# A change to a kernel

A Trainium2 kernel in Tile for eight cores. Each change is traced through the code before it is run; then its result is given, and at the end why.

## The inputs

From the reference program:

~~~python
kernel_name = 'mk_seq_postln_d1_jaxref_r4_2a0948'
_drawn_inputs = setup_float32
def setup_float32(seed: int=0):
    np.random.seed(seed)
    _w = jnp.asarray
    def _L0_attn_setup():
        import jax, jax.numpy as jnp
        import numpy as np
        N_EMBD = 256
        N_HEAD = 16
        HEAD_DIM = N_EMBD // N_HEAD
        ROPE_BASE = 10000.0
        def _apply_rotary(x, cos, sin):
            x1, x2 = (x[..., 0::2], x[..., 1::2])
            return jnp.concatenate([x1 * cos - x2 * sin, x1 * sin + x2 * cos], axis=-1)
        key = jax.random.key(0)
        k1, k2, k3, k4 = jax.random.split(key, 4)
        B, T, C = (4, 256, N_EMBD)
        x = jax.random.normal(k1, (B, T, C), dtype=jnp.float32)
        Wqkv = jax.random.normal(k2, (C, 3 * C), dtype=jnp.float32) * (1.0 / np.sqrt(C))
        Wproj = jax.random.normal(k3, (C, C), dtype=jnp.float32) * (1.0 / np.sqrt(C))
        cascade_w = jnp.ones((N_HEAD - 1,), dtype=jnp.float32) * 0.1
        return {'x': x, 'Wqkv': Wqkv, 'Wproj': Wproj, 'cascade_w': cascade_w}
    _L0_attn_in = _L0_attn_setup()
    def _L0_ffn_setup():
        import jax, jax.numpy as jnp
        import numpy as np
        B, S, H, I, E = (2, 1024, 256, 128, 8)
        key = jax.random.key(0)
        ks = jax.random.split(key, 5)
        scale_h = 1.0 / np.sqrt(H)
        scale_i = 1.0 / np.sqrt(I)
        return {'hidden_states': jax.random.normal(ks[0], (B, S, H), dtype=jnp.float32), 'gate_w': jax.random.normal(ks[1], (E, H), dtype=jnp.float32) * scale_h, 'w_gate': jax.random.normal(ks[2], (E, I, H), dtype=jnp.float32) * scale_h, 'w_up': jax.random.normal(ks[3], (E, I, H), dtype=jnp.float32) * scale_h, 'w_down': jax.random.normal(ks[4], (E, H, I), dtype=jnp.float32) * scale_i}
    _L0_ffn_in = _L0_ffn_setup()
    _d = {'L0_attn_x': _L0_attn_in['x'], 'L0_attn_Wqkv': _L0_attn_in['Wqkv'], 'L0_attn_Wproj': _L0_attn_in['Wproj'], 'L0_attn_cascade_w': _L0_attn_in['cascade_w'], 'L0_ffn_gate_w': _L0_ffn_in['gate_w'], 'L0_ffn_w_gate': _L0_ffn_in['w_gate'], 'L0_ffn_w_up': _L0_ffn_in['w_up'], 'L0_ffn_w_down': _L0_ffn_in['w_down']}
    _x0 = _d['L0_attn_x']
    _d['L0_attn_x'] = jax.random.normal(jax.random.fold_in(jax.random.key(0), 1), (16, 1024, 256), dtype=_x0.dtype)
    del _x0
    return _d
def setup_float32(seed=0):
    import zlib
    import numpy as np
    out = dict(_drawn_inputs(seed))
    spreads = {'L0_attn_cascade_w': (0.10000000149011612, 0.2)}
    factors = {}
    for name, (base, spread) in spreads.items():
        noise = np.random.default_rng([zlib.crc32(name.encode()), seed]).standard_normal(out[name].shape)
        drawn = base * np.exp(spread * noise) if base else spread * noise
        out[name] = jnp.asarray(drawn.astype(out[name].dtype))
    for name, factor in factors.items():
        out[name] = (out[name] * factor).astype(out[name].dtype)
    return out
def setup_inputs():
    return {k: jnp.asarray(v).astype(jnp.bfloat16) for k, v in setup_float32(0).items()}
~~~

## The kernel

This version passes the check below.

~~~python
import numpy as np
import ml_dtypes
import concourse.bass as bass
import concourse.tile as tile
from concourse.kernels.custom_comms.operand import get_peer_info
from concourse.libnrt import ArmIdentity
from concourse import mybir
BF = mybir.dt.bfloat16
F32 = mybir.dt.float32
ACT = mybir.ActivationFunctionType
ALU = mybir.AluOpType
AX = mybir.AxisListType
PSUM = bass.MemoryType.PSUM
_BY_LOGICAL = {a.logical: a for a in (ArmIdentity(k, n=128) for k in range(128))}
T = 1024
H = 16
NB = 2
NT = 16
NE = 8
OFF = {0: 0, 1: 1024, 7: 1920, 2: 2048, 6: 2816, 3: 3072, 5: 3712, 4: 4096}
EW = 4608
UNITS = [
    (0, 1024, [(0, 0, 512), (0, 512, 512)]),
    (1024, 1024, [(1, 0, 512), (1, 512, 384), (7, 0, 128)]),
    (2048, 1024, [(2, 0, 512), (2, 512, 256), (6, 0, 256)]),
    (3072, 1024, [(3, 0, 512), (3, 512, 128), (5, 0, 384)]),
    (4096, 512, [(4, 0, 512)]),
]
def input_shard_spec():
    return {"L0_attn_x": (("core_a", "core_b", "hbm"), None, None)}
def _tables():
    import jax.numpy as jnp
    inv = 1.0 / 10000.0 ** (jnp.arange(0, 16, 2, dtype=jnp.float32) / 16)
    t = jnp.arange(T, dtype=jnp.float32)
    tab = np.zeros((4, 4, 4, 8, T), np.float32)
    for h in range(H):
        fr = jnp.outer(t, inv * (10000.0 ** (h / H)))
        c = np.asarray(jnp.cos(fr)).T
        s = np.asarray(jnp.sin(fr)).T
        i, g = divmod(h, 4)
        tab[i, g, 0], tab[i, g, 1], tab[i, g, 2], tab[i, g, 3] = c, s, -s, c
    return np.ascontiguousarray(tab.reshape(4, 128, T).transpose(1, 0, 2))
def _consts():
    ident = np.eye(128, dtype=np.float32)
    p = np.arange(128)
    g, r, j = p // 32, (p // 8) % 4, p % 8
    R = (
        (g[:, None] == g[None, :])
        & (j[:, None] == j[None, :])
        & (r[:, None] % 2 == r[None, :] % 2)
    ).astype(np.float32)
    gm = (g[:, None] == np.arange(4)[None, :]).astype(np.float32)
    rank = np.tile((8 - np.arange(8))[None, :], (128, 1)).astype(np.float32)
    return np.concatenate([ident, R, gm, rank], axis=1)
def kernel(tc, ins, outs):
    nc = tc.nc
    x, wqkv, wproj, cw = ins["L0_attn_x"], ins["L0_attn_Wqkv"], ins["L0_attn_Wproj"], ins["L0_attn_cascade_w"]
    gate_w, w_gate, w_up, w_down = ins["L0_ffn_gate_w"], ins["L0_ffn_w_gate"], ins["L0_ffn_w_up"], ins["L0_ffn_w_down"]
    out = outs[0]
    tab_d = nc.inline_tensor(_tables().reshape(128, 4 * T), name="ropetab")
    con_d = nc.inline_tensor(_consts(), name="consts")
    from contextlib import ExitStack
    es = ExitStack()
    cst = es.enter_context(tc.tile_pool(name="cst", bufs=1))
    x_tok = cst.tile([128, NT, 256], BF, name="x_tok")
    attn = cst.tile([128, NT, 256], BF, name="attn")
    ident = cst.tile([128, 128], BF, name="ident")
    graw = cst.tile([8, 256], BF, name="graw")
    grawf = cst.tile([8, 256], F32, name="grawf")
    sel = cst.tile([8, NE, 128], BF, name="sel")
    Rm = cst.tile([128, 128], BF, name="Rm")
    con = cst.tile([128, 128 + 128 + 4 + 8], F32, name="con")
    gmask = con[:, 256:260]
    rank = con[:, 260:268]
    wp_sb = cst.tile([128, 2, 256], BF, name="wp_sb")
    gwT = cst.tile([128, 2, NE], BF, name="gwT")
    wgT = cst.tile([128, 2, NE, 128], BF, name="wgT")
    wuT = cst.tile([128, 2, NE, 128], BF, name="wuT")
    wdT = cst.tile([128, NE, 256], BF, name="wdT")
    wb = cst.tile([128, 16], F32, name="wb")
    xT = cst.tile([128, 2, NB * T], BF, name="xT")
    nc.sync.dma_start_transpose(out=xT[:, 0, 0:T], in_=x[0, :, 0:128])
    nc.sync.dma_start_transpose(out=xT[:, 1, 0:T], in_=x[0, :, 128:256])
    ps = ExitStack()
    ps_s = ps.enter_context(tc.tile_pool(name="ps_s", bufs=3, space=PSUM))
    ps_p = ps.enter_context(tc.tile_pool(name="ps_p", bufs=1, space=PSUM))
    ps_g = ps.enter_context(tc.tile_pool(name="ps_g", bufs=1, space=PSUM))
    sa = es.enter_context(tc.tile_pool(name="sa", bufs=2))
    x1 = [cst.tile([128, 4, 256], F32, name=f"x1_{c}") for c in range(4)]
    xsT = [cst.tile([128, 2, 512], BF, name=f"xsT{c}") for c in range(4)]
    nmT = [cst.tile([8, 512], BF, name=f"nmT{c}") for c in range(4)]
    def S32(shape):
        n = int(np.prod(shape))
        t_ = ps_s.tile([128, T], F32, name="S")[:, 0:n]
        return t_ if len(shape) == 1 else t_.rearrange("p (a c) -> p a c", a=shape[0])
    def S16():
        return ps_s.tile([128, 8, 128], BF, name="S")[:]
    def norm_coeffs(mv, k):
        vt = sa.tile([128, 8], F32, name="vt")[:, 0:k]
        it = sa.tile([128, 8], mybir.dt.int32, name="it")[:, 0:k]
        r = sa.tile([128, 8], F32, name="r")[:, 0:k]
        t_ = sa.tile([128, 8], F32, name="t_")[:, 0:k]
        nm = sa.tile([128, 8], F32, name="nm")[:, 0:k]
        nc.vector.tensor_scalar(vt, mv[:, 0:k, 1], 1e-5, None, ALU.add)
        nc.vector.tensor_scalar(it, vt.bitcast(mybir.dt.int32), 1, None, ALU.logical_shift_right)
        nc.vector.tensor_scalar(it, it, -1, 0x5F3759DF, ALU.mult, ALU.add)
        y0 = it.bitcast(F32)
        for _ in range(3):
            nc.vector.tensor_tensor(t_, y0, y0, ALU.mult)
            nc.vector.scalar_tensor_tensor(t_, t_, -0.5, vt, ALU.mult, ALU.mult)
            nc.vector.scalar_tensor_tensor(r, t_, 1.5, y0, ALU.add, ALU.mult)
            y0 = r
        nc.vector.scalar_tensor_tensor(nm, mv[:, 0:k, 0], -1.0, r, ALU.mult, ALU.mult)
        return r, nm
    def stage_a(c):
        y = x1[c][:]
        st6 = sa.tile([128, 4, 6], F32, name="st6")
        mv = sa.tile([128, 4, 2], F32, name="mv")
        pa = S16()
        for m in range(4):
            for kc in range(2):
                nc.tensor.transpose(pa[:, kc * 4 + m, :], attn[:, c * 4 + m, kc * 128 : (kc + 1) * 128], ident[:])
        aT = sa.tile([128, 8, 128], BF, name="aT")
        nc.scalar.copy(aT[:], pa)
        yield
        pb = S32([4, 256])
        for m in range(4):
            for kc in range(2):
                nc.tensor.matmul(pb[:, m, :], aT[:, kc * 4 + m, :], wp_sb[:, kc, :], start=kc == 0, stop=kc == 1)
        nc.vector.tensor_tensor(y, pb, x_tok[:, c * 4 : c * 4 + 4, :], ALU.add)
        for m in range(4):
            nc.vector.bn_stats(st6[:, m, :], y[:, m, :])
            nc.vector.bn_aggr(mv[:, m, :], st6[:, m, :])
        r, nm = norm_coeffs(mv, 4)
        hl = sa.tile([128, 2, 4, 256], BF, name="hl")
        for m in range(4):
            nc.scalar.activation(y[:, m, :], y[:, m, :], ACT.Identity, bias=nm[:, m : m + 1], scale=r[:, m : m + 1])
            nc.gpsimd.tensor_copy(hl[:, 0, m, :], y[:, m, :])
            nc.vector.tensor_tensor(hl[:, 1, m, :], y[:, m, :], hl[:, 0, m, :], ALU.subtract)
        yield
        xf = sa.tile([128, 2, 8, 128], BF, name="xf")
        for d in range(2):
            pc = S16()
            for m in range(4):
                for kc in range(2):
                    nc.tensor.transpose(pc[:, kc * 4 + m, :], hl[:, d, m, kc * 128 : (kc + 1) * 128], ident[:])
            if d:
                nc.vector.tensor_copy(xf[:, d, :, :], pc)
            else:
                nc.scalar.copy(xf[:, d, :, :], pc)
        yield
        pd = ps_g.tile([128, 512], F32, name="gps")
        for m in range(4):
            for n, (d, kc) in enumerate(((0, 0), (0, 1), (1, 0), (1, 1))):
                nc.tensor.matmul(
                    pd[:, m * 8 : m * 8 + 8], xf[:, d, kc * 4 + m, :], gwT[:, kc, :], start=n == 0, stop=n == 3
                )
        lg = pd[:, 0:32].rearrange("p (n e) -> p n e", n=4)
        mx = sa.tile([128, 4], F32, name="mx")
        m1 = sa.tile([128, 4, NE], F32, name="m1")
        m2 = sa.tile([128, 4], F32, name="m2")
        rw = sa.tile([128, 4], F32, name="rw")
        nm_ = sa.tile([128, 4, NE], BF, name="nm_")
        nc.vector.tensor_reduce(mx[:], lg, AX.X, ALU.max)
        nc.scalar.activation(rw[:], mx[:], ACT.Tanh, scale=0.5)
        nc.vector.tensor_tensor(m1[:], lg, mx[:].unsqueeze(2).broadcast_to([128, 4, NE]), ALU.is_equal)
        nc.vector.tensor_scalar(rw[:], rw[:], 0.5, 0.5, ALU.mult, ALU.add)
        xs = sa.tile([128, 4, 256], BF, name="xs")
        for m in range(4):
            eng = nc.gpsimd if m % 2 else nc.vector
            eng.tensor_scalar(xs[:, m, :], y[:, m, :], rw[:, m : m + 1], 1.0, ALU.mult, ALU.mult)
        nc.vector.tensor_tensor(m1[:], m1[:], rank.unsqueeze(1).broadcast_to([128, 4, NE]), ALU.mult)
        nc.vector.tensor_reduce(m2[:], m1[:], AX.X, ALU.max)
        nc.vector.tensor_tensor(nm_[:], m1[:], m2[:].unsqueeze(2).broadcast_to([128, 4, NE]), ALU.not_equal)
        yield
        pa2 = S16()
        for m in range(4):
            for kc in range(2):
                nc.tensor.transpose(pa2[:, kc * 4 + m, :], xs[:, m, kc * 128 : (kc + 1) * 128], ident[:])
        nc.scalar.copy(xsT[c][:].rearrange("p k (m c) -> p (k m) c", m=4), pa2)
        pk = ps_g.tile([128, 1024], BF, name="gps")
        for m in range(4):
            nc.tensor.transpose(pk[0:8, m * 128 : (m + 1) * 128], nm_[:, m, :], ident[:])
        nc.vector.tensor_copy(nmT[c][:], pk[0:8, 0:512])
        yield
    def step(*gens):
        for g in gens:
            next(g, None)
    ga = [stage_a(c) for c in range(4)]
    with ExitStack() as at:
        ap = at.enter_context(tc.tile_pool(name="ap", bufs=1))
        ep = at.enter_context(tc.tile_pool(name="ep", bufs=4))
        e2p = at.enter_context(tc.tile_pool(name="e2p", bufs=3))
        wk = at.enter_context(tc.tile_pool(name="wk", bufs=3))
        qkp = at.enter_context(tc.tile_pool(name="qkp", bufs=4))
        tbp = at.enter_context(tc.tile_pool(name="tbp", bufs=2))
        kpp = at.enter_context(tc.tile_pool(name="kpp", bufs=1))
        kp = at.enter_context(tc.tile_pool(name="kp", bufs=3))
        wq_sb = ap.tile([128, 2, 768], BF, name="wq_sb")
        warr = ap.tile([128, 2, 2, 4, 128], BF, name="warr")
        qkt = {}
        def alloc(kind, i, b):
            key = (kind, i, b)
            if key not in qkt:
                qkt[key] = qkp.tile([128, T], BF, name=kind)
            return qkt[key]
        tabs = {}
        def load_tab(i, eng):
            tabs[i] = tbp.tile([128, T], F32, name="tab")
            eng.dma_start(out=tabs[i][:], in_=tab_d[:, i * T : (i + 1) * T])
        v_sb = ap.tile([128, H, NT, 17], BF, name="v_sb")
        expb = [ap.tile([128, 8], F32, name=f"expb{b}") for b in range(NB)]
        wtmp = ap.tile([128, 16], BF, name="wtmp")
        for qk in (1, 0):
            for kc in range(2):
                nc.scalar.dma_start(
                    out=wq_sb[:, kc, qk * 256 : (qk + 1) * 256],
                    in_=wqkv[kc * 128 : (kc + 1) * 128, qk * 256 : (qk + 1) * 256],
                )
        nc.gpsimd.dma_start(out=con[:], in_=con_d[:, :])
        load_tab(0, nc.scalar)
        nc.scalar.dma_start(
            out=wq_sb[:, :, 512:768], in_=wqkv[:, 512:768].rearrange("(k p) c -> p k c", p=128)
        )
        nc.sync.dma_start_transpose(out=xT[:, 0, T : 2 * T], in_=x[1, :, 0:128])
        nc.sync.dma_start_transpose(out=xT[:, 1, T : 2 * T], in_=x[1, :, 128:256])
        load_tab(1, nc.gpsimd)
        nc.gpsimd.dma_start(out=wtmp[:, 0:15], in_=cw[:].unsqueeze(0).broadcast_to([128, 15]))
        nc.gpsimd.dma_start(out=wp_sb[:], in_=wproj[:, :].rearrange("(k p) c -> p k c", p=128))
        nc.gpsimd.dma_start(out=graw[:], in_=gate_w[:, :])
        for b in range(NB):
            nc.gpsimd.dma_start(out=x_tok[:, b * 8 : b * 8 + 8, :], in_=x[b].rearrange("(n p) c -> p n c", p=128))
        for kc in range(2):
            for wsrc, wdst in ((w_gate, wgT), (w_up, wuT)):
                nc.sync.dma_start_transpose(
                    out=wdst[:, kc, :, :].rearrange("p e i -> p (e i)"),
                    in_=wsrc[:, :, kc * 128 : (kc + 1) * 128].rearrange("e i c -> (e i) c"),
                )
        nc.sync.dma_start_transpose(
            out=wdT[:].rearrange("p e c -> p (e c)"), in_=w_down[:, :, :].rearrange("e c i -> (e c) i")
        )
        nc.vector.tensor_copy(Rm[:], con[:, 128:256])
        nc.vector.tensor_copy(ident[:], con[:, 0:128])
        nc.gpsimd.memset(v_sb[:, :, :, 16:17], 1.0)
        nc.gpsimd.memset(sel[:], 0.0)
        nc.gpsimd.affine_select(
            out=sel[:], in_=sel[:], pattern=[[-1, NE], [0, 128]], compare_op=ALU.not_equal, fill=-1e30, base=0, channel_multiplier=1
        )
        nc.vector.tensor_scalar(wb[:, 0:15], wtmp[:, 0:15], 1.0 / T, None, ALU.mult)
        nc.vector.tensor_copy(grawf[:], graw[:])
        for kc in range(2):
            pz = ps_g.tile([128, 512], F32, name="gps")
            nc.tensor.transpose(pz[:, 0:8], grawf[:, kc * 128 : (kc + 1) * 128], con[0:8, 0:8])
            nc.vector.tensor_copy(gwT[:, kc, :], pz[:, 0:8])
        for qk in (1, 0):
            for kc in range(2):
                for d in range(2):
                    src = wq_sb[:, kc, qk * 256 : (qk + 1) * 256].rearrange("p (h j r) -> p h r j", j=8, r=2)
                    dst = warr[:, qk, kc, :, :].rearrange("p i (g r d j) -> p (i g) r d j", g=4, r=2, d=2)[:, :, :, d, :]
                    eng = nc.gpsimd if d else nc.vector
                    eng.tensor_copy(dst, src)
        def qk_mm(qk, i, b):
            ps = ps_s.tile([128, T], F32, name="S")
            for half in range(2):
                for kc in range(2):
                    nc.tensor.matmul(
                        ps[:, half * 512 : (half + 1) * 512],
                        warr[:, qk, kc, i, :],
                        xT[:, kc, b * T + half * 512 : b * T + (half + 1) * 512],
                        start=kc == 0,
                        stop=kc == 1,
                    )
            return ps
        def projq(i, b):
            ps = qk_mm(0, i, b)
            nc.vector.tensor_tensor(alloc("qP", i, b)[:], ps[:], tabs[i][:], ALU.mult)
        kprods = {}
        def projk1(i, b):
            ps = qk_mm(1, i, b)
            kprod = kpp.tile([128, T], BF, name="kprod")
            nc.vector.tensor_tensor(kprod[:], ps[:], tabs[i][:], ALU.mult)
            kprods[(i, b)] = kprod
        def projk2(i, b):
            kprod = kprods.pop((i, b))
            ps2 = ps_s.tile([128, T], F32, name="S")
            for half in range(2):
                sl = slice(half * 512, (half + 1) * 512)
                nc.tensor.matmul(ps2[:, sl], Rm[:], kprod[:, sl], start=True, stop=True)
            nc.vector.tensor_copy(alloc("kR", i, b)[:], ps2[:])
        def vproj(b, q):
            ps = ps_s.tile([128, T], F32, name="S")
            for m in range(4):
                n = b * 8 + q * 4 + m
                for kc in range(2):
                    nc.tensor.matmul(
                        ps[:, m * 256 : (m + 1) * 256],
                        xT[:, kc, n * 128 : (n + 1) * 128],
                        wq_sb[:, kc, 512:768],
                        start=kc == 0,
                        stop=kc == 1,
                    )
            n0 = b * 8 + q * 4
            nc.vector.tensor_copy(
                v_sb[:, :, n0 : n0 + 4, 0:16],
                ps[:].rearrange("p (m h d) -> p h m d", m=4, h=16),
            )
        def kmask(h, b):
            i, g = divmod(h, 4)
            km = kp.tile([128, T], BF, name="km")
            nc.gpsimd.tensor_scalar(km[:], alloc("kR", i, b)[:], gmask[:, g : g + 1], 1.0, ALU.mult, ALU.mult)
            return km
        def unit(h, b, km, E, u):
            i = h // 4
            off, w, parts = UNITS[u]
            ps = ps_s.tile([128, T], F32, name="S")
            c = 0
            for j, t0, n in parts:
                q0 = 128 * j + t0
                nc.tensor.matmul(
                    ps[:, c : c + n], km[:, j * 128 : (j + 1) * 128], qkt[("qP", i, b)][:, q0 : q0 + n], start=True, stop=True
                )
                c += n
            nc.scalar.activation(E[:, off : off + w], ps[:, 0:w], ACT.Exp, scale=0.25)
        def diag(E):
            d0 = E[:, 0:4224].rearrange("p (a b) -> p a b", b=128)[:, 0:33:8, :]
            d1 = E[:, 1920 : 1920 + 1920].rearrange("p (a b) -> p a b", b=128)[:, 0:15:7, :]
            for dd, na in ((d0, 5), (d1, 3)):
                nc.gpsimd.affine_select(
                    out=dd, in_=dd, pattern=[[0, na], [1, 128]], compare_op=ALU.is_ge, fill=0.0, base=0, channel_multiplier=-1
                )
        def trans(E):
            E2 = e2p.tile([128, EW // 128, 128], BF, name="E2")
            nc.sync.dma_start_transpose(out=E2[:], in_=E[:])
            return E2
        def chain_pv(h, b, E):
            if h == 0:
                vp = v_sb[:, h, b * 8 : (b + 1) * 8, :]
            else:
                vpt = wk.tile([128, 8, 17], BF, name="vpt")
                nc.vector.tensor_tensor(
                    vpt[:], v_sb[:, h, b * 8 : (b + 1) * 8, :], expb[b][:].unsqueeze(2).broadcast_to([128, 8, 17]), ALU.mult
                )
                vp = vpt[:]
            pv = ps_p.tile([128, 512], F32, name="pv")
            pvv = pv[:, 0:136].rearrange("p (a d) -> p a d", d=17)
            for tb in range(8):
                for j in range(tb + 1):
                    o = OFF[j] + (tb - j) * 128
                    nc.tensor.matmul(pvv[:, tb, :], E[:, o : o + 128], vp[:, j, :], start=j == 0, stop=j == tb)
            r32 = wk.tile([128, 8], F32, name="r32")
            nc.vector.reciprocal(r32[:], pvv[:, :, 16])
            rb = None
            if h < H - 1:
                rb = wk.tile([128, 8], BF, name="rb")
                nc.vector.tensor_copy(rb[:], r32[:])
            nc.vector.tensor_tensor(
                attn[:, b * 8 : (b + 1) * 8, h * 16 : (h + 1) * 16],
                pvv[:, :, 0:16],
                r32[:].unsqueeze(2).broadcast_to([128, 8, 16]),
                ALU.mult,
            )
            return rb
        def chain_g(h, b, E2, rb):
            gps = ps_g.tile([128, 512], F32, name="gps")
            for j in range(8):
                for tb in range(j, 8):
                    nc.tensor.matmul(
                        gps[:, j : j + 1], E2[:, OFF[j] // 128 + tb - j, :], rb[:, tb : tb + 1], start=tb == j, stop=tb == 7
                    )
            if h == 0:
                return gps[:, 0:8]
            gt = wk.tile([128, 8], F32, name="gt")
            nc.vector.tensor_tensor(gt[:], gps[:, 0:8], expb[b][:], ALU.mult)
            return gt[:]
        def chain_x(h, b, src):
            nc.scalar.activation(expb[b][:], src, ACT.Exp, scale=wb[:, h : h + 1])
        for b in range(NB):
            projk1(0, b)
            projq(0, b)
            projk2(0, b)
            vproj(b, 0)
            vproj(b, 1)
        LEAD = 3
        order = [(h, 0) for h in range(LEAD)]
        for h in range(H - LEAD):
            order += [(h, 1), (h + LEAD, 0)]
        order += [(h, 1) for h in range(H - LEAD, H)]
        NK = len(order)
        pos = {it: k for k, it in enumerate(order)}
        LOOK = 3
        fillers = {}
        for i in range(1, 4):
            for b in range(NB):
                k0 = pos[(4 * i, b)]
                for n, f in enumerate((projk1, projk2, projq)):
                    fillers.setdefault(k0 - 6 + 2 * n, []).append(
                        lambda f=f, i=i, b=b: f(i, b)
                    )
        chains = {}
        for k, (h, b) in enumerate(order):
            kc = k + (LOOK if h < H - 1 else 2)
            kc = max(kc, pos[(h - 1, b)] + LOOK + 1) if h == H - 1 else kc
            chains.setdefault(kc, []).append((h, b))
        a_from = max(k for k, v in chains.items() if (H - 1, 0) in v)
        st = {}
        kms = {0: kmask(*order[0])}
        for k in range(max(chains) + 1):
            As = chains.get(k, [])
            if k < NK:
                h, b = order[k]
                if k in (1, 12):
                    load_tab(2 if k == 1 else 3, nc.gpsimd)
                km = kms.pop(k)
                E = ep.tile([128, EW], BF, name="E")
                unit(h, b, km, E, 0)
            rbs = [chain_pv(A[0], A[1], st[A][0]) for A in As]
            if k < NK:
                unit(h, b, km, E, 1)
                unit(h, b, km, E, 2)
                for f in fillers.get(k, []):
                    f()
                if k + 1 < NK:
                    kms[k + 1] = kmask(*order[k + 1])
                unit(h, b, km, E, 3)
            srcs = [chain_g(A[0], A[1], st[A][1], rb) if A[0] < H - 1 else None for A, rb in zip(As, rbs)]
            if k < NK:
                unit(h, b, km, E, 4)
            for A, src in zip(As, srcs):
                if src is not None:
                    chain_x(A[0], A[1], src)
            if k < NK:
                diag(E)
                st[(h, b)] = (E, trans(E) if h < H - 1 else None)
            if k > a_from:
                step(ga[0], ga[1])
    groups = [list(range(8))]
    with ExitStack() as t1:
        tp = t1.enter_context(tc.tile_pool(name="tp", bufs=1))
        wt = t1.enter_context(tc.tile_pool(name="wt", bufs=2))
        every = tp.tile([128, 7, NT, 256], BF, name="every")
        outt = [tp.tile([128, 4, 256], BF, name=f"outt{c}") for c in range(4)]
        def moe(c):
            hh = wt.tile([128, NE, 512], BF, name="hh")
            for e in range(NE):
                gu = S32([2, 512])
                nc.tensor.matmul(gu[:, 0, :], sel[:, e, :], nmT[c][:], start=True, stop=False)
                for kc in range(2):
                    nc.tensor.matmul(gu[:, 0, :], wgT[:, kc, e, :], xsT[c][:, kc, :], start=False, stop=kc == 1)
                for kc in range(2):
                    nc.tensor.matmul(gu[:, 1, :], wuT[:, kc, e, :], xsT[c][:, kc, :], start=kc == 0, stop=kc == 1)
                sg = wt.tile([128, 512], BF, name="sg")
                nc.scalar.activation(sg[:], gu[:, 0, :], ACT.Silu)
                nc.vector.tensor_tensor(hh[:, e, :], gu[:, 1, :], sg[:], ALU.mult)
                yield
            pd = S32([4, 256])
            z = wt.tile([128, 4, 256], F32, name="z")
            st6 = wt.tile([128, 4, 6], F32, name="st6b")
            mv = wt.tile([128, 4, 2], F32, name="mvb")
            for m in range(4):
                for e in range(NE):
                    nc.tensor.matmul(
                        pd[:, m, :], hh[:, e, m * 128 : (m + 1) * 128], wdT[:, e, :], start=e == 0, stop=e == NE - 1
                    )
            for m in range(4):
                nc.vector.tensor_tensor(z[:, m, :], pd[:, m, :], x1[c][:, m, :], ALU.add)
                nc.vector.bn_stats(st6[:, m, :], z[:, m, :])
                nc.vector.bn_aggr(mv[:, m, :], st6[:, m, :])
            r, nm = norm_coeffs(mv, 4)
            for m in range(4):
                nc.scalar.activation(outt[c][:, m, :], z[:, m, :], ACT.Identity, bias=nm[:, m : m + 1], scale=r[:, m : m + 1])
            yield
        ENG = mybir.EngineType
        with tc.collective(
            replica_groups=groups, shared_outs=[every[:]], sems=4, alternate_barrier_sems=True
        ) as cc:
            def send(c):
                for arm in tc.SwitchCoreId([ENG.Pool, ENG.SP], n=128):
                    rk = arm.logical % 8
                    base = arm.logical - rk
                    if rk:
                        p = get_peer_info(arm.pa, _BY_LOGICAL[base].pa)
                        cc.remote_dma(
                            every[:, rk - 1, c * 4 : c * 4 + 4, :].rearrange("p n c -> p (n c)"),
                            outt[c][:].rearrange("p n c -> p (n c)"),
                            remote_sem=cc.sems[c],
                            pid=p.peer_pid,
                            routing_id=p.peer_routing_id,
                            dma_engine_mask=p.peer_dma_mask,
                        )
                    else:
                        if c == 0:
                            cc.wait_entry_barrier(synchronizes=[every[:]])
                        inc = sum(
                            bin(get_peer_info(_BY_LOGICAL[base + q].pa, arm.pa).peer_dma_mask).count("1")
                            for q in range(1, 8)
                        )
                        cc.wait_inc(cc.sems[c], inc, acquire=[every[:, :, c * 4 : c * 4 + 4, :]])
                        for q in range(8):
                            src = outt[c][:] if q == 0 else every[:, q - 1, c * 4 : c * 4 + 4, :]
                            nc.sync.dma_start(
                                out=out[2 * q + c // 2, (c % 2) * 512 : (c % 2) * 512 + 512, :].rearrange(
                                    "(n p) c -> p n c", p=128
                                ),
                                in_=src,
                            )
            while next(ga[0], 1) is None:
                step(ga[1])
            m0 = moe(0)
            for _ in range(5):
                step(m0, ga[2], ga[3])
                step(m0)
            send(0)
            for c in range(1, 4):
                for _ in moe(c):
                    pass
                send(c)
    ps.close()
    es.close()
~~~

## The check

Each version is built for the chip and then run in the instruction-level simulator with its race detector on. The run must end, and the outputs must be finite and agree with the reference within bounds. A version can fail by a data race, a semaphore race, a deadlock, NaN or inf, wrong values, a read of memory that it has not written, or a refusal by the build. The simulator fills memory that was never written with NaN and refuses most reads of bytes that still belong to an earlier tile. Tile gives a tile its slot at its first write; tiles of one tag take their slots in the order in which the code first writes them, while other ready work may be reordered; a deadlock over slots is found when the kernel is built. The race detector takes semaphore waits and drains, with what follows from them, as order. Queue order serves between TensorE's matmuls and transposes, except in the row-tile case below; on another engine it does not order a compute instruction's write after an earlier compute instruction's read, whatever the distance. It also counts as data races, when nothing orders them, two engines on one PSUM bank and 32-partition quadrant, reads included; two matmuls from different row tiles of one tiling mode into one bank and quadrant; and two Pool instructions in which different Q7 cores both read or both write the same 16 partitions, the cores being counted from each operand's start partition. A wait on an engine's compute instruction covers its earlier compute instructions. Most reads of SBUF or PSUM bytes last written under another tensor's name are refused, padding included.

## Change 1, to the kernel above

~~~diff
--- before.py
+++ after.py
@@ -105,7 +105,7 @@
         nc.vector.tensor_scalar(it, vt.bitcast(mybir.dt.int32), 1, None, ALU.logical_shift_right)
         nc.vector.tensor_scalar(it, it, -1, 0x5F3759DF, ALU.mult, ALU.add)
         y0 = it.bitcast(F32)
-        for _ in range(3):
+        for _ in range(2):
             nc.vector.tensor_tensor(t_, y0, y0, ALU.mult)
             nc.vector.scalar_tensor_tensor(t_, t_, -0.5, vt, ALU.mult, ALU.mult)
             nc.vector.scalar_tensor_tensor(r, t_, 1.5, y0, ALU.add, ALU.mult)
@@ -211,54 +211,53 @@
         v_sb = ap.tile([128, H, NT, 17], BF, name="v_sb")
         expb = [ap.tile([128, 8], F32, name=f"expb{b}") for b in range(NB)]
         wtmp = ap.tile([128, 16], BF, name="wtmp")
-        for qk in (1, 0):
-            for kc in range(2):
-                nc.scalar.dma_start(
-                    out=wq_sb[:, kc, qk * 256 : (qk + 1) * 256],
-                    in_=wqkv[kc * 128 : (kc + 1) * 128, qk * 256 : (qk + 1) * 256],
-                )
         nc.gpsimd.dma_start(out=con[:], in_=con_d[:, :])
+        for kc in range(2):
+            nc.scalar.dma_start(out=wq_sb[:, kc, 256:512], in_=wqkv[kc * 128 : (kc + 1) * 128, 256:512])
         load_tab(0, nc.scalar)
+        nc.scalar.dma_start(out=wq_sb[:, :, 0:256], in_=wqkv[:, 0:256].rearrange("(k p) c -> p k c", p=128))
+        nc.sync.dma_start_transpose(out=xT[:, 0, T : 2 * T], in_=x[1, :, 0:128])
+        nc.sync.dma_start_transpose(out=xT[:, 1, T : 2 * T], in_=x[1, :, 128:256])
         nc.scalar.dma_start(
             out=wq_sb[:, :, 512:768], in_=wqkv[:, 512:768].rearrange("(k p) c -> p k c", p=128)
         )
-        nc.sync.dma_start_transpose(out=xT[:, 0, T : 2 * T], in_=x[1, :, 0:128])
-        nc.sync.dma_start_transpose(out=xT[:, 1, T : 2 * T], in_=x[1, :, 128:256])
-        load_tab(1, nc.gpsimd)
-        nc.gpsimd.dma_start(out=wtmp[:, 0:15], in_=cw[:].unsqueeze(0).broadcast_to([128, 15]))
-        nc.gpsimd.dma_start(out=wp_sb[:], in_=wproj[:, :].rearrange("(k p) c -> p k c", p=128))
-        nc.gpsimd.dma_start(out=graw[:], in_=gate_w[:, :])
-        for b in range(NB):
-            nc.gpsimd.dma_start(out=x_tok[:, b * 8 : b * 8 + 8, :], in_=x[b].rearrange("(n p) c -> p n c", p=128))
-        for kc in range(2):
-            for wsrc, wdst in ((w_gate, wgT), (w_up, wuT)):
-                nc.sync.dma_start_transpose(
-                    out=wdst[:, kc, :, :].rearrange("p e i -> p (e i)"),
-                    in_=wsrc[:, :, kc * 128 : (kc + 1) * 128].rearrange("e i c -> (e i) c"),
-                )
-        nc.sync.dma_start_transpose(
-            out=wdT[:].rearrange("p e c -> p (e c)"), in_=w_down[:, :, :].rearrange("e c i -> (e c) i")
-        )
-        nc.vector.tensor_copy(Rm[:], con[:, 128:256])
-        nc.vector.tensor_copy(ident[:], con[:, 0:128])
-        nc.gpsimd.memset(v_sb[:, :, :, 16:17], 1.0)
-        nc.gpsimd.memset(sel[:], 0.0)
-        nc.gpsimd.affine_select(
-            out=sel[:], in_=sel[:], pattern=[[-1, NE], [0, 128]], compare_op=ALU.not_equal, fill=-1e30, base=0, channel_multiplier=1
-        )
-        nc.vector.tensor_scalar(wb[:, 0:15], wtmp[:, 0:15], 1.0 / T, None, ALU.mult)
-        nc.vector.tensor_copy(grawf[:], graw[:])
-        for kc in range(2):
-            pz = ps_g.tile([128, 512], F32, name="gps")
-            nc.tensor.transpose(pz[:, 0:8], grawf[:, kc * 128 : (kc + 1) * 128], con[0:8, 0:8])
-            nc.vector.tensor_copy(gwT[:, kc, :], pz[:, 0:8])
         for qk in (1, 0):
             for kc in range(2):
                 for d in range(2):
                     src = wq_sb[:, kc, qk * 256 : (qk + 1) * 256].rearrange("p (h j r) -> p h r j", j=8, r=2)
                     dst = warr[:, qk, kc, :, :].rearrange("p i (g r d j) -> p (i g) r d j", g=4, r=2, d=2)[:, :, :, d, :]
-                    eng = nc.gpsimd if d else nc.vector
-                    eng.tensor_copy(dst, src)
+                    nc.vector.tensor_copy(dst, src)
+            if qk:
+                nc.vector.tensor_copy(Rm[:], con[:, 128:256])
+        def late_setup():
+            nc.gpsimd.memset(v_sb[:, :, :, 16:17], 1.0)
+            nc.vector.tensor_copy(ident[:], con[:, 0:128])
+            load_tab(1, nc.gpsimd)
+            nc.gpsimd.dma_start(out=wtmp[:, 0:15], in_=cw[:].unsqueeze(0).broadcast_to([128, 15]))
+            nc.vector.tensor_scalar(wb[:, 0:15], wtmp[:, 0:15], 1.0 / T, None, ALU.mult)
+        def later_setup():
+            nc.gpsimd.dma_start(out=wp_sb[:], in_=wproj[:, :].rearrange("(k p) c -> p k c", p=128))
+            nc.gpsimd.dma_start(out=graw[:], in_=gate_w[:, :])
+            for b in range(NB):
+                nc.gpsimd.dma_start(out=x_tok[:, b * 8 : b * 8 + 8, :], in_=x[b].rearrange("(n p) c -> p n c", p=128))
+            for kc in range(2):
+                for wsrc, wdst in ((w_gate, wgT), (w_up, wuT)):
+                    nc.sync.dma_start_transpose(
+                        out=wdst[:, kc, :, :].rearrange("p e i -> p (e i)"),
+                        in_=wsrc[:, :, kc * 128 : (kc + 1) * 128].rearrange("e i c -> (e i) c"),
+                    )
+            nc.sync.dma_start_transpose(
+                out=wdT[:].rearrange("p e c -> p (e c)"), in_=w_down[:, :, :].rearrange("e c i -> (e c) i")
+            )
+            nc.gpsimd.memset(sel[:], 0.0)
+            nc.gpsimd.affine_select(
+                out=sel[:], in_=sel[:], pattern=[[-1, NE], [0, 128]], compare_op=ALU.not_equal, fill=-1e30, base=0, channel_multiplier=1
+            )
+            nc.vector.tensor_copy(grawf[:], graw[:])
+            for kc in range(2):
+                pz = ps_g.tile([128, 512], F32, name="gps")
+                nc.tensor.transpose(pz[:, 0:8], grawf[:, kc * 128 : (kc + 1) * 128], con[0:8, 0:8])
+                nc.vector.tensor_copy(gwT[:, kc, :], pz[:, 0:8])
         def qk_mm(qk, i, b):
             ps = ps_s.tile([128, T], F32, name="S")
             for half in range(2):
@@ -374,12 +373,24 @@
             return gt[:]
         def chain_x(h, b, src):
             nc.scalar.activation(expb[b][:], src, ACT.Exp, scale=wb[:, h : h + 1])
-        for b in range(NB):
-            projk1(0, b)
-            projq(0, b)
-            projk2(0, b)
-            vproj(b, 0)
-            vproj(b, 1)
+        def first_proj(qk, half):
+            sl = slice(half * 512, (half + 1) * 512)
+            ps = ps_s.tile([128, T], F32, name="S")[:, 0:512]
+            for kc in range(2):
+                nc.tensor.matmul(ps, warr[:, qk, kc, 0, :], xT[:, kc, sl], start=kc == 0, stop=kc == 1)
+            if qk == 0:
+                nc.vector.tensor_tensor(alloc("qP", 0, 0)[:, sl], ps, tabs[0][:, sl], ALU.mult)
+                return
+            if half == 0:
+                kprods[(0, 0)] = kpp.tile([128, T], BF, name="kprod")
+            nc.vector.tensor_tensor(kprods[(0, 0)][:, sl], ps, tabs[0][:, sl], ALU.mult)
+            ps2 = ps_s.tile([128, T], F32, name="S")[:, 0:512]
+            nc.tensor.matmul(ps2, Rm[:], kprods[(0, 0)][:, sl], start=True, stop=True)
+            nc.scalar.copy(alloc("kR", 0, 0)[:, sl], ps2)
+        first_proj(1, 0)
+        first_proj(1, 1)
+        first_proj(0, 0)
+        first_proj(0, 1)
         LEAD = 3
         order = [(h, 0) for h in range(LEAD)]
         for h in range(H - LEAD):
@@ -393,9 +404,21 @@
             for b in range(NB):
                 k0 = pos[(4 * i, b)]
                 for n, f in enumerate((projk1, projk2, projq)):
-                    fillers.setdefault(k0 - 6 + 2 * n, []).append(
+                    fillers.setdefault(k0 - 6 + 2 * n + (b == 0 and i == 1), []).append(
                         lambda f=f, i=i, b=b: f(i, b)
                     )
+        for k0, f in (
+            (0, late_setup),
+            (0, lambda: vproj(0, 0)),
+            (0, lambda: vproj(0, 1)),
+            (1, lambda: projk1(0, 1)),
+            (1, lambda: projk2(0, 1)),
+            (1, lambda: projq(0, 1)),
+            (2, later_setup),
+            (2, lambda: vproj(1, 0)),
+            (3, lambda: vproj(1, 1)),
+        ):
+            fillers.setdefault(k0, []).append(f)
         chains = {}
         for k, (h, b) in enumerate(order):
             kc = k + (LOOK if h < H - 1 else 2)
@@ -408,8 +431,8 @@
             As = chains.get(k, [])
             if k < NK:
                 h, b = order[k]
-                if k in (1, 12):
-                    load_tab(2 if k == 1 else 3, nc.gpsimd)
+                if k in (4, 12):
+                    load_tab(2 if k == 4 else 3, nc.gpsimd)
                 km = kms.pop(k)
                 E = ep.tile([128, EW], BF, name="E")
                 unit(h, b, km, E, 0)
@@ -439,7 +462,7 @@
         wt = t1.enter_context(tc.tile_pool(name="wt", bufs=2))
         every = tp.tile([128, 7, NT, 256], BF, name="every")
         outt = [tp.tile([128, 4, 256], BF, name=f"outt{c}") for c in range(4)]
-        def moe(c):
+        def moe(c, parts=((0, 4),)):
             hh = wt.tile([128, NE, 512], BF, name="hh")
             for e in range(NE):
                 gu = S32([2, 512])
@@ -453,52 +476,57 @@
                 nc.vector.tensor_tensor(hh[:, e, :], gu[:, 1, :], sg[:], ALU.mult)
                 yield
             pd = S32([4, 256])
-            z = wt.tile([128, 4, 256], F32, name="z")
-            st6 = wt.tile([128, 4, 6], F32, name="st6b")
-            mv = wt.tile([128, 4, 2], F32, name="mvb")
             for m in range(4):
                 for e in range(NE):
                     nc.tensor.matmul(
                         pd[:, m, :], hh[:, e, m * 128 : (m + 1) * 128], wdT[:, e, :], start=e == 0, stop=e == NE - 1
                     )
-            for m in range(4):
-                nc.vector.tensor_tensor(z[:, m, :], pd[:, m, :], x1[c][:, m, :], ALU.add)
-                nc.vector.bn_stats(st6[:, m, :], z[:, m, :])
-                nc.vector.bn_aggr(mv[:, m, :], st6[:, m, :])
-            r, nm = norm_coeffs(mv, 4)
-            for m in range(4):
-                nc.scalar.activation(outt[c][:, m, :], z[:, m, :], ACT.Identity, bias=nm[:, m : m + 1], scale=r[:, m : m + 1])
+            for m0, m1_ in parts:
+                k = m1_ - m0
+                z = wt.tile([128, 4, 256], F32, name="z")[:, 0:k, :]
+                st6 = wt.tile([128, 4, 6], F32, name="st6b")
+                mv = wt.tile([128, 4, 2], F32, name="mvb")
+                nc.vector.tensor_tensor(z, pd[:, m0:m1_, :], x1[c][:, m0:m1_, :], ALU.add)
+                for m in range(k):
+                    nc.vector.bn_stats(st6[:, m, :], z[:, m, :])
+                    nc.vector.bn_aggr(mv[:, m, :], st6[:, m, :])
+                r, nm = norm_coeffs(mv, k)
+                for m in range(k):
+                    nc.scalar.activation(
+                        outt[c][:, m0 + m, :], z[:, m, :], ACT.Identity, bias=nm[:, m : m + 1], scale=r[:, m : m + 1]
+                    )
             yield
         ENG = mybir.EngineType
         with tc.collective(
-            replica_groups=groups, shared_outs=[every[:]], sems=4, alternate_barrier_sems=True
+            replica_groups=groups, shared_outs=[every[:]], sems=5, alternate_barrier_sems=True
         ) as cc:
-            def send(c):
+            def send(c, si, m0=0, m1_=4):
                 for arm in tc.SwitchCoreId([ENG.Pool, ENG.SP], n=128):
                     rk = arm.logical % 8
                     base = arm.logical - rk
                     if rk:
                         p = get_peer_info(arm.pa, _BY_LOGICAL[base].pa)
                         cc.remote_dma(
-                            every[:, rk - 1, c * 4 : c * 4 + 4, :].rearrange("p n c -> p (n c)"),
-                            outt[c][:].rearrange("p n c -> p (n c)"),
-                            remote_sem=cc.sems[c],
+                            every[:, rk - 1, c * 4 + m0 : c * 4 + m1_, :].rearrange("p n c -> p (n c)"),
+                            outt[c][:, m0:m1_, :].rearrange("p n c -> p (n c)"),
+                            remote_sem=cc.sems[si],
                             pid=p.peer_pid,
                             routing_id=p.peer_routing_id,
                             dma_engine_mask=p.peer_dma_mask,
                         )
                     else:
-                        if c == 0:
+                        if si == 0:
                             cc.wait_entry_barrier(synchronizes=[every[:]])
                         inc = sum(
                             bin(get_peer_info(_BY_LOGICAL[base + q].pa, arm.pa).peer_dma_mask).count("1")
                             for q in range(1, 8)
                         )
-                        cc.wait_inc(cc.sems[c], inc, acquire=[every[:, :, c * 4 : c * 4 + 4, :]])
+                        cc.wait_inc(cc.sems[si], inc, acquire=[every[:, :, c * 4 + m0 : c * 4 + m1_, :]])
                         for q in range(8):
-                            src = outt[c][:] if q == 0 else every[:, q - 1, c * 4 : c * 4 + 4, :]
+                            src = outt[c][:, m0:m1_, :] if q == 0 else every[:, q - 1, c * 4 + m0 : c * 4 + m1_, :]
+                            t0 = (c % 2) * 512
                             nc.sync.dma_start(
-                                out=out[2 * q + c // 2, (c % 2) * 512 : (c % 2) * 512 + 512, :].rearrange(
+                                out=out[2 * q + c // 2, t0 + m0 * 128 : t0 + m1_ * 128, :].rearrange(
                                     "(n p) c -> p n c", p=128
                                 ),
                                 in_=src,
@@ -509,10 +537,14 @@
             for _ in range(5):
                 step(m0, ga[2], ga[3])
                 step(m0)
-            send(0)
-            for c in range(1, 4):
+            send(0, 0)
+            for c in range(1, 3):
                 for _ in moe(c):
                     pass
-                send(c)
+                send(c, c)
+            for _ in moe(3, ((0, 2), (2, 4))):
+                pass
+            send(3, 3, 0, 2)
+            send(3, 4, 2, 4)
     ps.close()
     es.close()
~~~

### Trace

1. The diff, hunk by hunk.
 - `norm_coeffs`: Newton loop goes from 3 to 2 trips; touches `t_`, `r`.
 - Setup: `wq_sb` loads reordered; the `warr` copies all go to VectorE; most of the remaining setup moves into `late_setup` and `later_setup`.
 - `first_proj` replaces the block that did projections and `vproj` for both batches; tags `S` (ps_s, 3 slots), `kprod` (kpp), `kR`, `qP`.
 - Fillers: the (i=1, b=0) entries shift by one; nine extra entries at k = 0 to 3.
 - `load_tab(2)` moves from k=1 to k=4; tag `tab`, 2 slots.
 - `moe`: the epilogue runs over `parts`; one z add per part.
 - Collective: `sems=5`; `send` takes `si`, `m0`, `m1_`.
 - Final loop: chunk 3 is sent in two halves on sems 3 and 4.

2. Newton trips. The seed `0x5F3759DF` has relative error about 3.4e-2 before a step, roughly 1.8e-3 after one and about 5e-6 after two. Outputs are bf16, with spacing near 4e-3 relative. `y0 = r` still runs before `nm` reads `r`. Argmax routing sees one positive scale per row change by 5e-6, which keeps the order. This closes.

3. Setup loads. `wq_sb[:, kc, 256:512]` for both kc, `wq_sb[:, :, 0:256]` and `wq_sb[:, :, 512:768]` together cover all 768 columns. The `warr` loop reads 256:512 for qk=1 and 0:256 for qk=0, both after their loads. `Rm` is copied from `con`, loaded first on Pool. `ident`'s first reader is `stage_a`, stepped only at `k > a_from`, long after k=0. This closes.

4. `first_proj`. Calls are (1,0), (1,1), (0,0), (0,1). Each `S` slice is 512 fp32, one bank. `kprods[(0, 0)]` is created at half 0 and each half is read by the `Rm` matmul of the same call, so all four accesses of kprod(0,0) come before any filler. ScalarE `scalar.copy` from PSUM to bf16 SBUF is legal. `kR(0,0)` and `qP(0,0)` are both fully written before `kmask(*order[0])` and `unit`. `kprods[(0,0)]` is never popped, but no later instruction touches the tile, so its slot is released. This closes.

5. The order list, by hand: LEAD=3 gives positions 0 (0,0), 1 (1,0), 2 (2,0), 3 (0,1), 4 (3,0), 5 (1,1), 6 (4,0), 7 (2,1), and so on. In general (h,1) stands at 3+2h for h up to 12, and (h+3,0) at 4+2h. So `pos[(4, 0)]` is 6, `pos[(4, 1)]` is 11, `pos[(8, 0)]` is 14, `pos[(8, 1)]` is 19.

6. Are v_sb, wb and the tables ready for their readers? The first chain is (0,0) at k=3. `late_setup` and `vproj(0, ·)` run in the k=0 fillers, so the ones column, `v_sb` for b=0 and `wb` exist. Chain (0,1), at position 3, runs at k=6, after `vproj(1, 1)` at k=3. `kmask` for (0,1) is issued at k=2, after `projk2(0,1)` at k=1; `qP(0,1)` comes from the same k=1. `tabs[1]` is loaded in the k=0 fillers, before `projk1(1,0)`. These close.

7. Filler lists. For i=1, b=0 the key is `k0 - 6 + 2 * n + (b == 0 and i == 1)`, which gives 6-6+0+1=1 for `projk1`, 3 for `projk2`, 5 for `projq`. The loop over i and b runs before the new tuple loop, and both use `.append`. The list at k=1 is therefore: `projk1(1,0)`, `projk1(0,1)`, `projk2(0,1)`, `projq(0,1)`. The list at k=3 is `projk2(1,0)`, `vproj(1,1)`.

8. How many kprod tiles are live? `kpp = at.enter_context(tc.tile_pool(name="kpp", bufs=1))` is not in the diff, so the tag `kprod` has one slot. At k=1 `projk1(1,0)` writes kprod(1,0) with `nc.vector.tensor_tensor(kprod[:], ps[:], tabs[i][:], ALU.mult)`. Its only reader, the `Rm` matmuls of `projk2(1,0)`, stands at k=3. Next in the k=1 list, `projk1(0,1)` writes a second kprod. That first write needs the slot, which is free only after the k=3 matmuls.

9. Can the k=3 matmuls be pulled ahead to break this? They write `ps2 = ps_s.tile([128, T], F32, name="S")`. Tiles of tag `S` are first written in code order. Before that ps2 stands the ps2 of `projk2(0,1)` from k=1, whose first write is `nc.tensor.matmul(ps2[:, sl], Rm[:], kprod[:, sl], ...)` with kprod(0,1) as its input.
 The ring is: kprod(0,1) waits for release of kprod(1,0); that release waits for `projk2(1,0)`; its ps2 waits for the ps2 of `projk2(0,1)` to be first written; and that write waits for kprod(0,1). No engine choice or reordering opens it.

10. Was this ring present before? Previously `projk1(0,b)`, `projk2(0,b)` were complete pairs ahead of the loop, and `projk1(1,0)` at k=0 met its `projk2` at k=2 with no other kprod between. For the later ones: i=1,b=1 spans 5 to 7, i=2,b=0 spans 8 to 10, i=2,b=1 spans 13 to 15, i=3 spans 16 to 18 and 21 to 23. None overlaps. Only the new k=1 pair for (0,1) falls inside the 1-to-3 span.

11. Table slots. tab0's last reader is `projq(0,1)` at k=1 and tab1's is `projq(1,1)` at k=9. `load_tab(2)` at k=4 and `load_tab(3)` at k=12 take those slots, and tab2 is first read at k=8. This closes, apart from the ring.

12. `later_setup` at k=2 has its pz tiles on tag `gps`, first written before chain_g at k=3, and each is read at once by the `gwT` copy. After `later_setup`, `sel`, `wgT`, `wuT`, `wdT` are read only in the MoE. This closes.

13. MoE halves. z takes `[:, 0:k, :]` and both add inputs have k rows; one input is PSUM and the other SBUF, which keeps the Trainium skill's limit of one PSUM tensor input per VectorE instruction. `pd` is fully written before the parts. `outt[3]` gets rows 0:2 and then 2:4. `si` runs 0, 1, 2, 3, 4, within `sems=5`; each semaphore takes one increment total and one wait. Each half's `every` slice, 12:14 and 14:16, matches between sender and receiver, and DRAM rows t0+0..256 and t0+256..512 are disjoint. This closes.

14. Weighing. Values, collectives and initialisation show no fault. The single `kprod` slot is asked for twice with the first tile's reader behind the second tile's reader, and the tag order of `S` shuts the way out. That holds on every schedule. The forecast is a deadlock over slots, found while the kernel is being built, at the k=1 fillers.

Verdict before the run: it deadlocks (chance of passing: 4 in 100).

### Result

The version deadlocked.

~~~text
concourse.bass_interp.DeadlockException: Deadlock detected!
Tile tab_506 (needed by I-507, InstDMACopy from kernel.py::210) is waiting for a slot of tag 'tab' (without tag= or offset=, a tile's tag is its name) of pool 'tbp' (bufs=2); all of that tag's slots are held by tab_171, tab_230.
Tile kprod_295 (needed by I-296, InstTensorTensor from kernel.py::280) is waiting for a slot of tag 'kprod' (without tag= or offset=, a tile's tag is its name) of pool 'kpp' (bufs=1); all of that tag's slots are held by kprod_288.
If the tiles on a line above must be live at the same time, raise bufs= for their tag or give some of them another tag.
Core 0, ins I-298, InstMatmult from kernel.py::287 deadlocked waiting for instruction I-296, InstTensorTensor from kernel.py::280 to complete in instruction I-298
Core 0, ins I-299, InstMatmult from kernel.py::287 deadlocked waiting for instruction I-296, InstTensorTensor from kernel.py::280 to complete in instruction I-299
Core 0, ins I-299, InstMatmult from kernel.py::287 deadlocked waiting for instruction I-298, InstMatmult from kernel.py::287 to start in instruction I-299
Core 0, ins I-301, InstTensorCopy from kernel.py::288 deadlocked waiting for instruction I-298, InstMatmult from kernel.py::287 to complete in instruction I-301
Core 0, ins I-301, InstTensorCopy from kernel.py::288 deadlocked waiting for instruction I-299, InstMatmult from kernel.py::287 to complete in instruction I-301
Core 0, ins I-303, InstMatmult from kernel.py::265 deadlocked waiting for instruction I-298, InstMatmult from kernel.py::287 to start in instruction I-303
Core 0, ins I-304, InstMatmult from kernel.py::265 deadlocked waiting for instruction I-298, InstMatmult from kernel.py::287 to start in instruction I-304
Core 0, ins I-304, InstMatmult from kernel.py::265 deadlocked waiting for instruction I-303, InstMatmult from kernel.py::265 to start in instruction I-304
[cut]
~~~

## Trying a fix

Steps 8 and 9 found this: `kprod_288` is kprod(1,0), `kprod_295` is kprod(0,1), I-296 its first write and I-298 `projk2(0,1)`. `tab_506`, `load_tab(2)`, follows from stalled table readers. The (0,1) pair must precede `projk1(1,0)`; k=0 does that, while `bufs=2` exceeds SBUF.

~~~diff
--- before.py
+++ after.py
@@ -412,7 +412,7 @@
             (0, lambda: vproj(0, 0)),
             (0, lambda: vproj(0, 1)),
-            (1, lambda: projk1(0, 1)),
-            (1, lambda: projk2(0, 1)),
-            (1, lambda: projq(0, 1)),
+            (0, lambda: projk1(0, 1)),
+            (0, lambda: projk2(0, 1)),
+            (0, lambda: projq(0, 1)),
             (2, later_setup),
             (2, lambda: vproj(1, 0)),
~~~

At k=0 kprod(0,1) is written and read before `projk1(1,0)` asks for the slot at k=1, and tab0's last reader precedes `load_tab(2)`. The one-slot pool stays, so SBUF, with about 0.9 KB per partition to spare by count, does not grow. `qkp` holds four tiles per tag. The remaining risk is a second fault in parts never run: the fifth semaphore, half sends or two Newton trips. Chance of passing: 88 in 100.

The patched version passed the check.

The run confirms that finishing the (0,1) pair at k=0 cures the fault; the patched version was not run on a chip. It gives up the k=1 place of `projk1(0,1)`, `projk2(0,1)` and `projq(0,1)`. "must precede `projk1(1,0)`" is too strong: `projk2(1,0)` placed directly after its `projk1` would also separate the pairs. "`bufs=2` exceeds SBUF" rests on a hand count that no run tested.

## Why change 1 failed

The rule that decides the case comes from the check's text: tiles of one tag are first written in code order. A one-slot tag therefore needs each tile's last reader to be able to run before the next tile's first write. In the kernel before the change, every `kprod` pair was finished before the next `projk1`, both ahead of the loop and in the fillers.

On a chip. The build stops while the instructions are being ordered, so no program exists and nothing reaches a chip.

The trace in hindsight. The forecast was right. Steps 7 to 9 decided it: the k=1 list, the single `kprod` slot, and the order of `S` tiles that stops the k=3 matmuls being pulled ahead. Step 10's spans recount correctly: 5 to 7, 8 to 10, 13 to 15, 16 to 18, 21 to 23.

Step 13 is false in "one wait" (the one total per slot is right on the receiving core): `cc.wait_inc` by default only announces a count and executes nothing. Per slot, the seven output copies that read `every` wait for it.

The failing run settled the ring but tested neither the two Newton trips nor the split send. The patched version keeps both and passed, so the check accepts them together. No second fault showed.

To carry over. When work is moved into a software-pipelined schedule, write out each step's list and count, per tag, the tiles written but not yet read by their last reader. Compare that count with `bufs`, then check whether another tag's first-write order keeps the reader from moving ahead.
